# A change to a kernel

A Trainium2 kernel in Tile. Each change is traced through the code before it is run; then its result is given, and at the end why.

## The inputs

From the reference program:

~~~python
kernel_name = 'mk_prb_d1_jaxref_r4_2cd30c'
def setup_inputs(seed: int=0):
    np.random.seed(seed)
    _w = jnp.asarray
    def _L0_attn_setup():
        import jax, jax.numpy as jnp
        import numpy as np
        NUM_HEADS = 16
        HIDDEN = 256
        HEAD_DIM = HIDDEN // NUM_HEADS
        B, L = (1, 512)
        key = jax.random.key(seed)
        ks = jax.random.split(key, 5)
        scale = 1.0 / np.sqrt(HIDDEN)
        x = jax.random.normal(ks[0], (B, L, HIDDEN), dtype=jnp.float32)
        Wq = jax.random.normal(ks[1], (HIDDEN, HIDDEN), dtype=jnp.float32) * scale
        Wk = jax.random.normal(ks[2], (HIDDEN, HIDDEN), dtype=jnp.float32) * scale
        Wv = jax.random.normal(ks[3], (HIDDEN, HIDDEN), dtype=jnp.float32) * scale
        Wo = jax.random.normal(ks[4], (HIDDEN, HIDDEN), dtype=jnp.float32) * scale
        return {'x': x, 'Wq': Wq, 'Wk': Wk, 'Wv': Wv, 'Wo': Wo}
    _L0_attn_in = _L0_attn_setup()
    def _L0_ffn_setup():
        import jax, jax.numpy as jnp
        import numpy as np
        B, S, H, I, E, TOP_K = (1, 512, 256, 512, 8, 2)
        key = jax.random.key(seed)
        ks = jax.random.split(key, 6)
        x = jax.random.normal(ks[0], (B, S, H), dtype=jnp.float32)
        Wr = jax.random.normal(ks[1], (H, E), dtype=jnp.float32) * (1.0 / np.sqrt(H))
        br = jnp.zeros((E,), dtype=jnp.float32)
        W1 = jax.random.normal(ks[2], (E, H, I), dtype=jnp.float32) * (1.0 / np.sqrt(H))
        W3 = jax.random.normal(ks[3], (E, H, I), dtype=jnp.float32) * (1.0 / np.sqrt(H))
        W2 = jax.random.normal(ks[4], (E, I, H), dtype=jnp.float32) * (1.0 / np.sqrt(I))
        return {'x': x, 'Wr': Wr, 'br': br, 'W1': W1, 'W3': W3, 'W2': W2}
    _L0_ffn_in = _L0_ffn_setup()
    _d = {'L0_attn_x': _L0_attn_in['x'], 'L0_attn_Wq': _L0_attn_in['Wq'], 'L0_attn_Wk': _L0_attn_in['Wk'], 'L0_attn_Wv': _L0_attn_in['Wv'], 'L0_attn_Wo': _L0_attn_in['Wo'], 'L0_ffn_Wr': _L0_ffn_in['Wr'], 'L0_ffn_br': _L0_ffn_in['br'], 'L0_ffn_W1': _L0_ffn_in['W1'], 'L0_ffn_W3': _L0_ffn_in['W3'], 'L0_ffn_W2': _L0_ffn_in['W2']}
    _x0 = _d['L0_attn_x']
    _d['L0_attn_x'] = jax.random.normal(jax.random.fold_in(jax.random.key(seed), 1), (8, 1024, 256), dtype=_x0.dtype)
    del _x0
    return _d
~~~

## The kernel

This version passes the check below.

~~~python
from contextlib import ExitStack
import concourse.bass as bass
import concourse.tile as tile
from concourse import mybir
from concourse._compat import with_exitstack
from concourse.masks import make_identity
F32 = mybir.dt.float32
I32 = mybir.dt.int32
AF = mybir.ActivationFunctionType
ALU = mybir.AluOpType
AX = mybir.AxisListType
P = 128
HEADS = 16
HD = 16
HALF = P // HD
PAIR = 2 * HD
EPS_NORM = 1e-5
EPS_DEN = 1e-6
@with_exitstack
def tile_attention_moe(
    ctx: ExitStack,
    tc: tile.TileContext,
    x: bass.AP,
    wqT: bass.AP,
    wkT: bass.AP,
    wvT: bass.AP,
    woT: bass.AP,
    wr: bass.AP,
    br: bass.AP,
    w1: bass.AP,
    w3: bass.AP,
    w2: bass.AP,
    out: bass.AP,
):
    nc = tc.nc
    B, L, H = x.shape
    E, _, I = w1.shape
    KC = H // P
    IC = I // P
    TB = 512
    NCH = TB // P
    N = B * L
    NBLK = N // TB
    BLK_PER_SEQ = L // TB
    NT = N // P
    NS = 2 * NT
    assert NS == P
    NF = NS + E - 1
    NFP = NF + 1
    xf = x.flatten_outer_dims().rearrange("(t c p) h -> t p c h", p=P, c=NCH)
    of = out.flatten_outer_dims().rearrange("(t c p) h -> t p c h", p=P, c=NCH)
    const = ctx.enter_context(tc.tile_pool(name="const", bufs=1))
    dram = ctx.enter_context(tc.tile_pool(name="dram", bufs=1, space=bass.MemoryType.DRAM))
    xpool = ctx.enter_context(tc.tile_pool(name="xpool", bufs=3))
    one = ctx.enter_context(tc.tile_pool(name="one", bufs=1))
    two = ctx.enter_context(tc.tile_pool(name="two", bufs=2))
    three = ctx.enter_context(tc.tile_pool(name="three", bufs=3))
    four = ctx.enter_context(tc.tile_pool(name="four", bufs=4))
    ps_mm = ctx.enter_context(tc.tile_pool(name="ps_mm", bufs=4, space=bass.MemoryType.PSUM))
    ps_y = ctx.enter_context(tc.tile_pool(name="ps_y", bufs=2, space=bass.MemoryType.PSUM))
    ps_t = ctx.enter_context(tc.tile_pool(name="ps_t", bufs=2, space=bass.MemoryType.PSUM))
    xn_d = dram.tile([N, H], F32, name="xn_d")
    xnT_d = dram.tile([NBLK, P, KC * TB], F32, name="xnT_d")
    base_d = dram.tile([NBLK, P, NCH * H], F32, name="base_d")
    y_d = dram.tile([2 * N + P, H], F32, name="y_d")
    xn_f = xn_d.rearrange("(t c p) h -> t p c h", p=P, c=NCH)
    y_f = y_d[0 : 2 * N, :].rearrange("(j t c p) h -> j t p c h", p=P, c=NCH, j=2)
    def load_x(t, name="xb"):
        xb = xpool.tile([P, NCH, H], F32, tag="xb", name=f"{name}{t}")
        nc.sync.dma_start(out=xb, in_=xf[t])
        return xb
    xbs = {t: load_x(t) for t in range(2)}
    wq_sb = const.tile([P, KC, H], F32, name="wq_sb")
    wkv_sb = const.tile([P, KC, 2, H], F32, name="wkv_sb")
    wo_sb = const.tile([P, KC, H], F32, name="wo_sb")
    wr_sb = const.tile([P, KC, E], F32, name="wr_sb")
    br_sb = const.tile([P, E], F32, name="br_sb")
    nc.scalar.dma_start(out=wr_sb, in_=wr.rearrange("(k p) e -> p k e", p=P))
    nc.scalar.dma_start(out=br_sb, in_=br.partition_broadcast(P))
    nc.scalar.dma_start(out=wq_sb, in_=wqT.rearrange("(k p) o -> p k o", p=P))
    nc.scalar.dma_start(out=wkv_sb[:, :, 0, :], in_=wkT.rearrange("(k p) o -> p k o", p=P))
    nc.scalar.dma_start(out=wkv_sb[:, :, 1, :], in_=wvT.rearrange("(k p) o -> p k o", p=P))
    nc.scalar.dma_start(out=wo_sb, in_=woT.rearrange("(k p) o -> p k o", p=P))
    w13_sb = const.tile([P, E * 2 * KC * I], F32, name="w13_sb")
    w2_sb = const.tile([P, E * IC * H], F32, name="w2_sb")
    w13_v = w13_sb.rearrange("p (e s k i) -> p e s k i", e=E, s=2, k=KC)
    w2_v = w2_sb.rearrange("p (e c h) -> p e c h", e=E, c=IC)
    def load_expert(e):
        nc.scalar.dma_start(out=w13_v[:, e, 0], in_=w1[e].rearrange("(k p) i -> p k i", p=P))
        nc.scalar.dma_start(out=w13_v[:, e, 1], in_=w3[e].rearrange("(k p) i -> p k i", p=P))
        nc.scalar.dma_start(out=w2_v[:, e], in_=w2[e].rearrange("(c p) h -> p c h", p=P))
    ident = const.tile([P, P], F32, name="ident")
    make_identity(nc, ident)
    causal = const.tile([P, P], F32, name="causal")
    nc.gpsimd.memset(causal, 1.0)
    nc.gpsimd.affine_select(
        out=causal, in_=causal, pattern=[[1, P]], compare_op=ALU.is_ge,
        fill=0.0, base=0, channel_multiplier=-1,
    )
    before = const.tile([P, P], F32, name="before")
    nc.gpsimd.memset(before, 1.0)
    nc.gpsimd.affine_select(
        out=before, in_=before, pattern=[[1, P]], compare_op=ALU.is_ge,
        fill=0.0, base=-1, channel_multiplier=-1,
    )
    ones = const.tile([P, P], F32, name="ones")
    nc.gpsimd.memset(ones, 1.0)
    own = const.tile([P, HALF], F32, name="own")
    nc.gpsimd.memset(own, 1.0)
    nc.gpsimd.affine_select(
        out=own, in_=own, pattern=[[-HD, HALF]], compare_op=ALU.is_ge,
        fill=0.0, base=0, channel_multiplier=1,
    )
    nc.gpsimd.affine_select(
        out=own, in_=own, pattern=[[HD, HALF]], compare_op=ALU.is_ge,
        fill=0.0, base=HD - 1, channel_multiplier=-1,
    )
    def iota(name, n, step, base, mult):
        it = const.tile([P, n], F32, name=name)
        nc.gpsimd.iota(
            it, pattern=[[step, n]], base=base, channel_multiplier=mult,
            allow_small_or_imprecise_dtypes=True,
        )
        return it
    cols = iota("cols", NFP, 1, 0, 0)
    desc = iota("desc", E, -1, E, 0)
    spare = iota("spare", 1, 0, 2 * N + 1, 1)
    ids = iota("ids", NS, P, 1, 1)
    neg_half = const.tile([P, NCH], F32, name="neg_half")
    nc.gpsimd.memset(neg_half, -0.5)
    own4 = const.tile([P, 4], F32, name="own4")
    nc.vector.tensor_tensor(own4, own[:, 0:4], own[:, 4:8], ALU.add)
    heads = const.tile([P, P], F32, name="heads")
    nc.vector.tensor_copy(
        heads.rearrange("p (h d) -> p h d", d=HD), own.unsqueeze(2).to_broadcast([P, HALF, HD])
    )
    va = const.tile([P, NCH, HALF, 2, PAIR], F32, name="va")
    nc.gpsimd.memset(va, 0.0)
    causal_b = causal.unsqueeze(1).to_broadcast([P, 4, P])
    own_q = own4.unsqueeze(2).to_broadcast([P, 4, P])
    heads_b = heads.unsqueeze(1).to_broadcast([P, KC, P])
    lg_all = const.tile([P, NT, E], F32, name="lg_all")
    def norm_route(t, xb):
        st = two.tile([P, NCH, 6], F32, tag="st", name="st")
        mv = two.tile([P, NCH, 2], F32, tag="mv", name="mv")
        for c in range(NCH):
            nc.vector.bn_stats(st[:, c, :], xb[:, c, :])
            nc.vector.bn_aggr(mv[:, c, :], st[:, c, :])
        ve = two.tile([P, NCH], F32, tag="ve", name="ve")
        nc.vector.tensor_scalar(ve, mv[:, :, 1], EPS_NORM, None, ALU.add)
        rstd = two.tile([P, NCH], F32, tag="rstd", name="rstd")
        nc.gpsimd.tensor_tensor(rstd, ve, neg_half, ALU.pow)
        xn = two.tile([P, NCH, H], F32, tag="big", name="xn")
        for c in range(NCH):
            nc.vector.tensor_scalar(
                xn[:, c, :], xb[:, c, :], mv[:, c, 0:1], rstd[:, c : c + 1],
                ALU.subtract, ALU.mult,
            )
        nc.sync.dma_start(out=xn_f[t], in_=xn)
        xnT = two.tile([P, KC, TB], F32, tag="xnT", name="xnT")
        for k in range(KC):
            tp = ps_t.tile([P, TB], F32, tag="t", name="tp")
            for c in range(NCH):
                nc.tensor.transpose(
                    tp[:, bass.ts(c, P)], xn[:, c, bass.ts(k, P)], ident
                )
            nc.scalar.copy(xnT[:, k, :], tp)
        nc.sync.dma_start(out=xnT_d[t], in_=xnT.rearrange("p k l -> p (k l)"))
        lg_ps = ps_y.tile([P, NCH, E], F32, tag="y", name="lg_ps")
        for c in range(NCH):
            for k in range(KC):
                nc.tensor.matmul(
                    lg_ps[:, c, :], lhsT=xnT[:, k, bass.ts(c, P)], rhs=wr_sb[:, k, :],
                    start=(k == 0), stop=(k == KC - 1),
                )
        nc.vector.tensor_tensor(
            lg_all[:, bass.ts(t, NCH), :], lg_ps,
            br_sb.unsqueeze(1).to_broadcast([P, NCH, E]), ALU.add,
        )
    for t in range(NBLK):
        norm_route(t, xbs.pop(t))
        if t + 2 < NBLK:
            xbs[t + 2] = load_x(t + 2)
        if t % 2:
            load_expert(t // 2)
    def big(name):
        return two.tile([P, NS, E], F32, tag="big", name=name)
    hit = big("hit")
    desc_b = desc.unsqueeze(1).to_broadcast([P, NT, E])
    best = const.tile([P, 2, NT], F32, name="best")
    cand = big("cand")
    lg = lg_all
    for j in range(2):
        nc.vector.tensor_reduce(best[:, j], lg, op=ALU.max, axis=AX.X)
        same = cand[:, bass.ts(j, NT), :]
        nc.vector.tensor_tensor(
            same, lg, best[:, j].unsqueeze(2).to_broadcast([P, NT, E]), ALU.is_equal
        )
        nc.vector.tensor_tensor(same, same, desc_b, ALU.mult)
        first = two.tile([P, NT], F32, tag="first", name="first")
        nc.vector.tensor_reduce(first, same, op=ALU.max, axis=AX.X)
        nc.vector.tensor_tensor(
            hit[:, bass.ts(j, NT), :], desc_b, first.unsqueeze(2).to_broadcast([P, NT, E]),
            ALU.is_equal,
        )
        if j == 0:
            rest = two.tile([P, NT, E], F32, tag="act", name="rest")
            nc.vector.scalar_tensor_tensor(
                rest.rearrange("p t e -> p (t e)"),
                hit[:, 0:NT, :].rearrange("p t e -> p (t e)"), -3.0e38,
                lg.rearrange("p t e -> p (t e)"), ALU.mult, ALU.add,
            )
            lg = rest
    wt = const.tile([P, 2, NT], F32, name="wt")
    diff = two.tile([P, NT], F32, tag="first", name="diff")
    nc.vector.tensor_tensor(diff, best[:, 1], best[:, 0], ALU.subtract)
    ed = two.tile([P, NT], F32, tag="first", name="ed")
    nc.scalar.activation(ed, diff, AF.Exp)
    den2 = two.tile([P, NT], F32, tag="den2", name="den2")
    nc.vector.tensor_scalar(den2, ed, 1.0, None, ALU.add)
    nc.vector.reciprocal(wt[:, 0], den2)
    nc.vector.tensor_tensor(wt[:, 1], ed, wt[:, 0], ALU.mult)
    tot_ps = ps_y.tile([P, E], F32, tag="y", name="tot_ps")
    for e in range(E):
        nc.tensor.matmul(
            tot_ps[:, e : e + 1], lhsT=hit[:, :, e], rhs=ones[:, 0:1], start=True, stop=True
        )
    tot = one.tile([P, E], F32, tag="tot", name="tot")
    nc.vector.tensor_copy(tot, tot_ps)
    size_ps = ps_y.tile([P, E], F32, tag="y", name="size_ps")
    nc.tensor.matmul(size_ps, lhsT=ones, rhs=tot, start=True, stop=True)
    tiles_i = one.tile([P, E], I32, tag="tiles_i", name="tiles_i")
    nc.vector.tensor_scalar(tiles_i, size_ps, float(P - 1), None, ALU.add)
    nc.vector.tensor_scalar(tiles_i, tiles_i, 7, None, ALU.arith_shift_right)
    upto = const.tile([P, E], F32, name="upto")
    nc.vector.tensor_copy(upto, tiles_i)
    size_t = one.tile([P, E], F32, tag="size_t", name="size_t")
    nc.vector.tensor_copy(size_t, tiles_i)
    for e in range(1, E):
        nc.vector.tensor_tensor(
            upto[:, e : e + 1], upto[:, e - 1 : e], size_t[:, e : e + 1], ALU.add
        )
    start_at = one.tile([P, E], F32, tag="start_at", name="start_at")
    nc.vector.tensor_tensor(start_at, upto, size_t, ALU.subtract)
    nc.vector.tensor_scalar(start_at, start_at, float(P), None, ALU.mult)
    past = big("past")
    te = one.tile([P, NS + E], F32, tag="te", name="te")
    for a, b in ((0, NS), (NS, NFP)):
        n = b - a
        nc.vector.tensor_tensor(
            past[0:1, 0:n, :], cols[0:1, a:b].unsqueeze(2).to_broadcast([1, n, E]),
            upto[0:1, :].unsqueeze(1).to_broadcast([1, n, E]), ALU.is_ge,
        )
        nc.vector.tensor_reduce(te[0:1, a:b], past[0:1, 0:n, :], op=ALU.add, axis=AX.X)
    te_i = const.tile([P, NS + E], I32, name="te_i")
    nc.vector.tensor_scalar(te_i[0:1, 0:NFP], te[0:1, 0:NFP], float(E - 1), None, ALU.min)
    earlier = big("earlier")
    nc.vector.tensor_tensor(
        earlier, before.unsqueeze(2).to_broadcast([P, NS, E]),
        tot.unsqueeze(1).to_broadcast([P, NS, E]), ALU.mult,
    )
    place = one.tile([P, NS], F32, tag="s0", name="place")
    for s in range(2):
        part = bass.ts(s, NT)
        pos_ps = ps_mm.tile([P, NT, E], F32, tag="mm", name="pos_ps")
        flat = pos_ps.rearrange("p t e -> p (t e)")
        nc.tensor.matmul(
            flat, lhsT=before, rhs=hit[:, part, :].rearrange("p t e -> p (t e)"),
            start=True, stop=False,
        )
        nc.tensor.matmul(
            flat, lhsT=ones, rhs=earlier[:, part, :].rearrange("p t e -> p (t e)"),
            start=False, stop=True,
        )
        pos = two.tile([P, NT, E], F32, tag="act", name="pos")
        nc.vector.tensor_tensor(
            pos, pos_ps, start_at.unsqueeze(1).to_broadcast([P, NT, E]), ALU.add
        )
        nc.vector.tensor_tensor(pos, pos, hit[:, part, :], ALU.mult)
        nc.vector.tensor_reduce(place[:, part], pos, op=ALU.add, axis=AX.X)
    place_i = one.tile([P, NS], I32, tag="s1", name="place_i")
    nc.vector.tensor_copy(place_i, place)
    lo_i = one.tile([P, NS], I32, tag="s0", name="lo_i")
    nc.vector.tensor_scalar(lo_i, place_i, P - 1, None, ALU.bitwise_and)
    hi_i = one.tile([P, NS], I32, tag="s2", name="hi_i")
    nc.vector.tensor_scalar(hi_i, place_i, 7, None, ALU.arith_shift_right)
    lo = const.tile([P, NS], F32, name="lo")
    nc.vector.tensor_copy(lo, lo_i)
    hi = const.tile([P, NS], F32, name="hi")
    nc.vector.tensor_copy(hi, hi_i)
    def elu1(dst, z, n):
        neg = two.tile([P, TB], F32, tag="neg", name="neg")
        nc.scalar.activation(neg[:, :n], z, AF.Relu, scale=-1.0)
        nc.scalar.activation(neg[:, :n], neg[:, :n], AF.Exp, scale=-1.0)
        nc.vector.scalar_tensor_tensor(dst, z, 0.0, neg[:, :n], ALU.max, ALU.add)
    def own_v(c, a, b):
        pairs = va[:, c, a:b].rearrange("p g s d -> p g (s d)")
        return pairs.rearrange("p g (q d) -> p g q d", d=HD)[:, :, 0:4:3, :]
    sums = [None]
    def project(t, xnT):
        qT = one.tile([P, KC, TB], F32, tag="qT", name="qT")
        for o in range(KC):
            z = ps_mm.tile([P, TB], F32, tag="mm", name="zq")
            for k in range(KC):
                nc.tensor.matmul(
                    z, lhsT=wq_sb[:, k, bass.ts(o, P)], rhs=xnT[:, k, :],
                    start=(k == 0), stop=(k == KC - 1),
                )
            elu1(qT[:, o, :], z, TB)
        kn = one.tile([P, NCH, H], F32, tag="kn", name="kn")
        for c in range(NCH):
            z = ps_mm.tile([P, 2, H], F32, tag="mm", name="zkv")
            for k in range(KC):
                nc.tensor.matmul(
                    z.rearrange("p a h -> p (a h)"),
                    lhsT=xnT[:, k, bass.ts(c, P)],
                    rhs=wkv_sb[:, k].rearrange("p a h -> p (a h)"),
                    start=(k == 0), stop=(k == KC - 1),
                )
            elu1(kn[:, c, :], z[:, 0, :], H)
            nc.scalar.copy(
                own_v(c, 0, HALF), z[:, 1, :].rearrange("p (g s d) -> p g s d", d=HD, s=2)
            )
        kT = one.tile([P, KC, TB], F32, tag="kT", name="kT")
        upto_t = two.tile([P, KC], F32, tag="upto_t", name="upto_t")
        rden = one.tile([P, KC, TB], F32, tag="rden", name="rden")
        fresh = t % BLK_PER_SEQ == 0
        for o in range(KC):
            tp = ps_t.tile([P, TB], F32, tag="t", name="tp")
            for c in range(NCH):
                nc.tensor.transpose(
                    tp[:, bass.ts(c, P)], kn[:, c, bass.ts(o, P)], ident
                )
            nc.scalar.copy(kT[:, o, :], tp)
            ksum = two.tile([P, TB], F32, tag="neg", name="ksum")
            nc.vector.tensor_tensor_scan(
                ksum, ones[:, 0:1].to_broadcast([P, TB]), kT[:, o, :],
                0.0 if fresh else sums[0][:, o : o + 1], ALU.mult, ALU.add,
            )
            nc.vector.tensor_copy(upto_t[:, o : o + 1], ksum[:, TB - 1 : TB])
            nc.vector.tensor_tensor(ksum, qT[:, o, :], ksum, ALU.mult)
            den = ps_mm.tile([P, TB], F32, tag="mm", name="den")
            nc.tensor.matmul(den, lhsT=heads, rhs=ksum, start=True, stop=True)
            nc.vector.tensor_scalar(rden[:, o, :], den, EPS_DEN, None, ALU.max)
            nc.vector.reciprocal(rden[:, o, :], rden[:, o, :])
        sums[0] = upto_t
        return qT, kT, kn, rden
    state = [None]
    def scores(c, qT, kT, kn, first, last):
        span = bass.ts(c, P)
        s_sb = []
        for hh in range(KC):
            qm = two.tile([P, 4, P], F32, tag="qm", name="qm")
            nc.gpsimd.tensor_tensor(
                qm, qT[:, hh, span].unsqueeze(1).to_broadcast([P, 4, P]), own_q, ALU.mult
            )
            for g in range(2):
                rows = slice(64 * g, 64 * g + 64)
                s_ps = ps_mm.tile([P, 4, P], F32, tag="mm", name="s_ps")
                nc.tensor.matmul(
                    s_ps.rearrange("p h l -> p (h l)"), lhsT=kT[rows, hh, span],
                    rhs=qm[rows].rearrange("p h l -> p (h l)"), start=True, stop=True,
                )
                sm = four.tile([P, 4, P], F32, tag="s_sb", name="s_sb")
                nc.vector.tensor_tensor(sm, s_ps, causal_b, ALU.mult)
                s_sb.append(sm)
        before_c = state[0]
        if not last:
            kv_ps = ps_t.tile([P, KC, P], F32, tag="t", name="kv_ps")
            for hh in range(KC):
                nc.tensor.matmul(
                    kv_ps[:, hh, :], lhsT=kn[:, c, bass.ts(hh, P)],
                    rhs=own_v(c, 4 * hh, 4 * hh + 4), start=True, stop=True,
                )
            new = three.tile([P, KC, P], F32, tag="kv", name="kv")
            nc.vector.tensor_tensor(new, kv_ps, heads_b, ALU.mult)
            if not first:
                nc.vector.tensor_tensor(new, new, before_c, ALU.add)
            state[0] = new
        return s_sb, before_c
    def attend(c, xb, s_sb, before_c, qT, rden, first):
        span = bass.ts(c, P)
        o_ps = ps_t.tile([P, KC, P], F32, tag="t", name="o_ps")
        if not first:
            for hh in range(KC):
                nc.tensor.matmul(
                    o_ps[:, hh, :], lhsT=before_c[:, hh, :], rhs=qT[:, hh, span],
                    start=(hh == 0), stop=False, skip_group_check=True,
                )
        for hh in range(KC):
            for par in range(2):
                for r in range(4):
                    h = 2 * r + par
                    nc.tensor.matmul(
                        o_ps[32 * r : 32 * r + 32, hh, :],
                        lhsT=va[:, c, 4 * hh + r, par, :],
                        rhs=s_sb[2 * hh + h // 4][:, h % 4, :],
                        start=(first and par == 0), stop=(par == 1), skip_group_check=True,
                    )
        oT = two.tile([P, KC, P], F32, tag="oT", name="oT")
        nc.vector.tensor_tensor(oT, o_ps, rden[:, :, span], ALU.mult)
        a_ps = ps_y.tile([P, H], F32, tag="y", name="a_ps")
        for hh in range(2):
            nc.tensor.matmul(
                a_ps, lhsT=oT[:, hh, :], rhs=wo_sb[:, hh, :],
                start=(hh == 0), stop=(hh == 1),
            )
        nc.vector.tensor_tensor(xb[:, c, :], a_ps, xb[:, c, :], ALU.add)
    def attention_steps(t, done):
        xb = load_x(t, "xa")
        xnT = two.tile([P, KC, TB], F32, tag="xnT", name="xnT")
        nc.sync.dma_start(out=xnT.rearrange("p k l -> p (k l)"), in_=xnT_d[t])
        qT, kT, kn, rden = project(t, xnT)
        yield
        for c in range(NCH):
            first = t % BLK_PER_SEQ == 0 and c == 0
            last = t % BLK_PER_SEQ == BLK_PER_SEQ - 1 and c == NCH - 1
            parts = scores(c, qT, kT, kn, first, last)
            yield
            attend(c, xb, *parts, qT, rden, first)
            if c == NCH - 1:
                done(t, xb)
            yield
    def keep(t, xb):
        nc.sync.dma_start(out=base_d[t], in_=xb.rearrange("p c h -> p (c h)"))
    def ffn_front(j):
        xg = three.tile([P, H], F32, tag="xg", name="xg")
        nc.gpsimd.indirect_dma_start(
            out=xg, out_offset=None, in_=xn_d[:, :],
            in_offset=bass.IndirectOffsetOnAxis(ap=src_i[:, j : j + 1], axis=0),
        )
        e = nc.values_load(
            te_i[0:1, j : j + 1], engines=[mybir.EngineType.PE], min_val=0, max_val=E - 1,
            skip_runtime_bounds_check_because="a minimum with E - 1 of a count",
        )
        tp = ps_t.tile([P, KC, P], F32, tag="t", name="xg_t")
        for k in range(KC):
            nc.tensor.transpose(tp[:, k, :], xg[:, bass.ts(k, P)], ident)
        xgT = two.tile([P, KC, P], F32, tag="xgT", name="xgT")
        nc.scalar.copy(xgT, tp)
        gu = []
        for s in range(2):
            ps = ps_mm.tile([P, I], F32, tag="mm", name="gu_ps")
            for k in range(KC):
                nc.tensor.matmul(
                    ps, lhsT=xgT[:, k, :],
                    rhs=w13_sb[:, bass.ds(e * (2 * KC * I) + (s * KC + k) * I, I)],
                    start=(k == 0), stop=(k == KC - 1),
                )
            gu.append(ps)
        act = two.tile([P, I], F32, tag="act", name="act")
        nc.scalar.activation(act, gu[0], AF.Silu)
        nc.vector.tensor_tensor(act, gu[1], act, ALU.mult)
        return j, e, act
    def ffn_back(j, e, h):
        tp = ps_t.tile([P, IC, P], F32, tag="t", name="h_t")
        for i in range(IC):
            nc.tensor.transpose(tp[:, i, :], h[:, bass.ts(i, P)], ident)
        hT = two.tile([P, IC, P], F32, tag="hT", name="hT")
        nc.scalar.copy(hT, tp)
        y_ps = ps_y.tile([P, H], F32, tag="y", name="y_ps")
        for i in range(IC):
            nc.tensor.matmul(
                y_ps, lhsT=hT[:, i, :], rhs=w2_sb[:, bass.ds(e * (IC * H) + i * H, H)],
                start=(i == 0), stop=(i == IC - 1),
            )
        y = three.tile([P, H], F32, tag="y", name="y")
        nc.vector.tensor_copy(y, y_ps)
        nc.gpsimd.indirect_dma_start(
            out=y_d[:, :],
            out_offset=bass.IndirectOffsetOnAxis(ap=dst_i[:, j : j + 1], axis=0),
            in_=y, in_offset=None,
        )
    def combine(t, xb):
        for j in range(2):
            y = two.tile([P, NCH, H], F32, tag="big", name="yc")
            nc.sync.dma_start(out=y, in_=y_f[j, t])
            for c in range(NCH):
                T = t * NCH + c
                nc.vector.scalar_tensor_tensor(
                    xb[:, c, :], y[:, c, :], wt[:, j, T : T + 1], xb[:, c, :],
                    ALU.mult, ALU.add,
                )
        nc.sync.dma_start(out=of[t], in_=xb)
    def fetch_combine(t):
        xb = xpool.tile([P, NCH, H], F32, tag="xb", name="xc")
        nc.sync.dma_start(out=xb.rearrange("p c h -> p (c h)"), in_=base_d[t])
        combine(t, xb)
    steps = attention_steps(0, keep)
    sm_ps = ps_y.tile([P, NFP], F32, tag="y", name="sm_ps")
    for T in range(NS):
        if T % 15 == 0:
            next(steps)
        row = three.tile([P, P], F32, tag="xg", name="row")
        nc.gpsimd.tensor_scalar(row, cols[:, 0:P], lo[:, T : T + 1], None, ALU.is_equal)
        col = three.tile([P, NFP], F32, tag="y", name="col")
        nc.vector.tensor_scalar(
            col, cols, hi[:, T : T + 1], ids[:, T : T + 1], ALU.is_equal, ALU.mult
        )
        nc.tensor.matmul(sm_ps, lhsT=row, rhs=col, start=(T == 0), stop=(T == NS - 1))
    for _ in steps:
        pass
    slot = one.tile([P, NFP], F32, tag="s0", name="slot")
    nc.vector.tensor_scalar(slot, sm_ps, -1.0, None, ALU.add)
    dst_f = one.tile([P, NFP], F32, tag="s1", name="dst_f")
    nc.vector.tensor_scalar(dst_f, slot, 0.0, spare[:, 0:1], ALU.is_lt, ALU.mult)
    dst_i = const.tile([P, NFP], I32, name="dst_i")
    nc.vector.tensor_tensor(dst_i, dst_f, slot, ALU.add)
    src_f = one.tile([P, NFP], F32, tag="s2", name="src_f")
    nc.vector.tensor_scalar(src_f, slot, float(N), -float(N), ALU.is_ge, ALU.mult)
    nc.vector.tensor_tensor(src_f, src_f, slot, ALU.add)
    src_i = const.tile([P, NFP], I32, name="src_i")
    nc.vector.tensor_scalar(src_i, src_f, 0.0, None, ALU.max)
    LAST = 3
    STEPS = 1 + 2 * NCH
    held = {}
    todo = [
        (t, k) for t in range(1, NBLK - LAST) for k in range(STEPS)
    ]
    made = 0
    waiting = None
    for n, (t, k) in enumerate(todo):
        if k == 0:
            steps = attention_steps(t, keep)
        next(steps)
        if k == STEPS - 1:
            for _ in steps:
                pass
        while made < NF and made < (n + 1) * NF / len(todo):
            new = ffn_front(made)
            if waiting:
                ffn_back(*waiting)
            waiting = new
            made += 1
    ffn_back(*waiting)
    fetched = 0
    for t in range(NBLK - LAST, NBLK):
        steps = attention_steps(t, combine)
        for k in range(STEPS):
            next(steps)
            n = (t - NBLK + LAST) * STEPS + k + 1
            while fetched < NBLK - LAST and fetched < n * (NBLK - LAST) / 15:
                fetch_combine(fetched)
                fetched += 1
        for _ in steps:
            pass
_OUT = ((8, 1024, 256), "float32")
def kernel(**inputs):
    import numpy as _np
    import concourse.bacc as _bacc
    import concourse.tile as _tile
    from concourse import mybir as _mybir
    from concourse.bass_utils import run_bass_kernel_spmd as _run
    given = {
        "x": inputs["L0_attn_x"],
        "wqT": _np.asarray(inputs["L0_attn_Wq"]).T,
        "wkT": _np.asarray(inputs["L0_attn_Wk"]).T,
        "wvT": _np.asarray(inputs["L0_attn_Wv"]).T,
        "woT": _np.asarray(inputs["L0_attn_Wo"]).T,
        "wr": inputs["L0_ffn_Wr"],
        "br": inputs["L0_ffn_br"],
        "w1": inputs["L0_ffn_W1"],
        "w3": inputs["L0_ffn_W3"],
        "w2": inputs["L0_ffn_W2"],
    }
    nc = _bacc.Bacc("TRN2", target_bir_lowering=False, num_devices=1)
    arrays, args = {}, []
    for name, a in given.items():
        a = _np.ascontiguousarray(a)
        arrays[f"in_{name}_dram"] = a
        args.append(nc.dram_tensor(f"in_{name}_dram", a.shape, _mybir.dt.from_np(a.dtype), kind="ExternalInput").ap())
    shape, dtype = _OUT
    args.append(nc.dram_tensor("out_0_dram", shape, _mybir.dt.from_np(_np.dtype(dtype)), kind="ExternalOutput").ap())
    with _tile.TileContext(nc) as tc:
        tile_attention_moe(tc, *args)
    r = _run(nc, [arrays], core_ids=[0])
    return r.results[0]["out_0_dram"]
~~~

## The check

Each version is built for the chip and then run in the instruction-level simulator with its race detector on. The run must end, and the outputs must be finite and agree with the reference within bounds. A version can fail by a data race, a semaphore race, a deadlock, NaN or inf, wrong values, a read of memory that it has not written, or a refusal by the build. The simulator fills memory that was never written with NaN and refuses most reads of bytes that still belong to an earlier tile. Tile gives a tile its slot at its first write; tiles of one tag take their slots in the order in which the code first writes them, while other ready work may be reordered; a deadlock over slots is found when the kernel is built.

## Change 1, to the kernel above

~~~diff
--- before.py
+++ after.py
@@ -47,29 +47,30 @@
     assert NS == P
     NF = NS + E - 1
     NFP = NF + 1
+    ROW = H + 2
     xf = x.flatten_outer_dims().rearrange("(t c p) h -> t p c h", p=P, c=NCH)
     of = out.flatten_outer_dims().rearrange("(t c p) h -> t p c h", p=P, c=NCH)
     const = ctx.enter_context(tc.tile_pool(name="const", bufs=1))
     dram = ctx.enter_context(tc.tile_pool(name="dram", bufs=1, space=bass.MemoryType.DRAM))
     xpool = ctx.enter_context(tc.tile_pool(name="xpool", bufs=3))
     one = ctx.enter_context(tc.tile_pool(name="one", bufs=1))
+    big = ctx.enter_context(tc.tile_pool(name="big", bufs=1))
     two = ctx.enter_context(tc.tile_pool(name="two", bufs=2))
     three = ctx.enter_context(tc.tile_pool(name="three", bufs=3))
     four = ctx.enter_context(tc.tile_pool(name="four", bufs=4))
     ps_mm = ctx.enter_context(tc.tile_pool(name="ps_mm", bufs=4, space=bass.MemoryType.PSUM))
     ps_y = ctx.enter_context(tc.tile_pool(name="ps_y", bufs=2, space=bass.MemoryType.PSUM))
     ps_t = ctx.enter_context(tc.tile_pool(name="ps_t", bufs=2, space=bass.MemoryType.PSUM))
-    xn_d = dram.tile([N, H], F32, name="xn_d")
+    xs_d = dram.tile([NF * P + P, ROW], F32, name="xs_d")
+    acc_d = dram.tile([N + P, H], F32, name="acc_d")
     xnT_d = dram.tile([NBLK, P, KC * TB], F32, name="xnT_d")
-    base_d = dram.tile([NBLK, P, NCH * H], F32, name="base_d")
-    y_d = dram.tile([2 * N + P, H], F32, name="y_d")
-    xn_f = xn_d.rearrange("(t c p) h -> t p c h", p=P, c=NCH)
-    y_f = y_d[0 : 2 * N, :].rearrange("(j t c p) h -> j t p c h", p=P, c=NCH, j=2)
-    def load_x(t, name="xb"):
+    acc_f = acc_d[0:N, :].rearrange("(t c p) h -> t p c h", p=P, c=NCH)
+    slots_f = xs_d[N * 2 : NF * P, :].rearrange("(s p) w -> p s w", p=P)
+    def load_x(t, source, name="xb"):
         xb = xpool.tile([P, NCH, H], F32, tag="xb", name=f"{name}{t}")
-        nc.sync.dma_start(out=xb, in_=xf[t])
+        nc.sync.dma_start(out=xb, in_=source[t])
         return xb
-    xbs = {t: load_x(t) for t in range(2)}
+    xbs = {t: load_x(t, xf) for t in range(2)}
     wq_sb = const.tile([P, KC, H], F32, name="wq_sb")
     wkv_sb = const.tile([P, KC, 2, H], F32, name="wkv_sb")
     wo_sb = const.tile([P, KC, H], F32, name="wo_sb")
@@ -81,14 +82,9 @@
     nc.scalar.dma_start(out=wkv_sb[:, :, 0, :], in_=wkT.rearrange("(k p) o -> p k o", p=P))
     nc.scalar.dma_start(out=wkv_sb[:, :, 1, :], in_=wvT.rearrange("(k p) o -> p k o", p=P))
     nc.scalar.dma_start(out=wo_sb, in_=woT.rearrange("(k p) o -> p k o", p=P))
-    w13_sb = const.tile([P, E * 2 * KC * I], F32, name="w13_sb")
+    xn_all = big.tile([P, NT, ROW], F32, tag="w13", name="xn_all")
     w2_sb = const.tile([P, E * IC * H], F32, name="w2_sb")
-    w13_v = w13_sb.rearrange("p (e s k i) -> p e s k i", e=E, s=2, k=KC)
     w2_v = w2_sb.rearrange("p (e c h) -> p e c h", e=E, c=IC)
-    def load_expert(e):
-        nc.scalar.dma_start(out=w13_v[:, e, 0], in_=w1[e].rearrange("(k p) i -> p k i", p=P))
-        nc.scalar.dma_start(out=w13_v[:, e, 1], in_=w3[e].rearrange("(k p) i -> p k i", p=P))
-        nc.scalar.dma_start(out=w2_v[:, e], in_=w2[e].rearrange("(c p) h -> p c h", p=P))
     ident = const.tile([P, P], F32, name="ident")
     make_identity(nc, ident)
     causal = const.tile([P, P], F32, name="causal")
@@ -124,8 +120,15 @@
         return it
     cols = iota("cols", NFP, 1, 0, 0)
     desc = iota("desc", E, -1, E, 0)
-    spare = iota("spare", 1, 0, 2 * N + 1, 1)
-    ids = iota("ids", NS, P, 1, 1)
+    number = const.tile([P, NT], I32, name="number")
+    nc.gpsimd.iota(number, pattern=[[P, NT]], base=0, channel_multiplier=1)
+    row = iota("row", 1, 0, 0, 1)
+    beyond = iota("beyond", 1, 0, NF * P, 1)
+    empty = const.tile([P, ROW], F32, name="empty")
+    nc.gpsimd.memset(empty, 0.0)
+    nc.gpsimd.iota(empty.bitcast(I32)[:, H + 1 : ROW], pattern=[[0, 1]], base=N, channel_multiplier=1)
+    nc.scalar.dma_start(out=slots_f, in_=empty.unsqueeze(1).to_broadcast([P, E - 1, ROW]))
+    nc.scalar.dma_start(out=acc_d[N : N + P, :], in_=empty[:, 0:H])
     neg_half = const.tile([P, NCH], F32, name="neg_half")
     nc.gpsimd.memset(neg_half, -0.5)
     own4 = const.tile([P, 4], F32, name="own4")
@@ -150,13 +153,12 @@
         nc.vector.tensor_scalar(ve, mv[:, :, 1], EPS_NORM, None, ALU.add)
         rstd = two.tile([P, NCH], F32, tag="rstd", name="rstd")
         nc.gpsimd.tensor_tensor(rstd, ve, neg_half, ALU.pow)
-        xn = two.tile([P, NCH, H], F32, tag="big", name="xn")
+        xn = xn_all[:, bass.ts(t, NCH), :]
         for c in range(NCH):
             nc.vector.tensor_scalar(
-                xn[:, c, :], xb[:, c, :], mv[:, c, 0:1], rstd[:, c : c + 1],
+                xn[:, c, 0:H], xb[:, c, :], mv[:, c, 0:1], rstd[:, c : c + 1],
                 ALU.subtract, ALU.mult,
             )
-        nc.sync.dma_start(out=xn_f[t], in_=xn)
         xnT = two.tile([P, KC, TB], F32, tag="xnT", name="xnT")
         for k in range(KC):
             tp = ps_t.tile([P, TB], F32, tag="t", name="tp")
@@ -165,7 +167,7 @@
                     tp[:, bass.ts(c, P)], xn[:, c, bass.ts(k, P)], ident
                 )
             nc.scalar.copy(xnT[:, k, :], tp)
-        nc.sync.dma_start(out=xnT_d[t], in_=xnT.rearrange("p k l -> p (k l)"))
+        nc.scalar.dma_start(out=xnT_d[t], in_=xnT.rearrange("p k l -> p (k l)"))
         lg_ps = ps_y.tile([P, NCH, E], F32, tag="y", name="lg_ps")
         for c in range(NCH):
             for k in range(KC):
@@ -180,15 +182,13 @@
     for t in range(NBLK):
         norm_route(t, xbs.pop(t))
         if t + 2 < NBLK:
-            xbs[t + 2] = load_x(t + 2)
-        if t % 2:
-            load_expert(t // 2)
-    def big(name):
+            xbs[t + 2] = load_x(t + 2, xf)
+    def full(name):
         return two.tile([P, NS, E], F32, tag="big", name=name)
-    hit = big("hit")
+    hit = full("hit")
     desc_b = desc.unsqueeze(1).to_broadcast([P, NT, E])
     best = const.tile([P, 2, NT], F32, name="best")
-    cand = big("cand")
+    cand = full("cand")
     lg = lg_all
     for j in range(2):
         nc.vector.tensor_reduce(best[:, j], lg, op=ALU.max, axis=AX.X)
@@ -243,7 +243,7 @@
     start_at = one.tile([P, E], F32, tag="start_at", name="start_at")
     nc.vector.tensor_tensor(start_at, upto, size_t, ALU.subtract)
     nc.vector.tensor_scalar(start_at, start_at, float(P), None, ALU.mult)
-    past = big("past")
+    past = full("past")
     te = one.tile([P, NS + E], F32, tag="te", name="te")
     for a, b in ((0, NS), (NS, NFP)):
         n = b - a
@@ -254,7 +254,7 @@
         nc.vector.tensor_reduce(te[0:1, a:b], past[0:1, 0:n, :], op=ALU.add, axis=AX.X)
     te_i = const.tile([P, NS + E], I32, name="te_i")
     nc.vector.tensor_scalar(te_i[0:1, 0:NFP], te[0:1, 0:NFP], float(E - 1), None, ALU.min)
-    earlier = big("earlier")
+    earlier = full("earlier")
     nc.vector.tensor_tensor(
         earlier, before.unsqueeze(2).to_broadcast([P, NS, E]),
         tot.unsqueeze(1).to_broadcast([P, NS, E]), ALU.mult,
@@ -278,16 +278,33 @@
         )
         nc.vector.tensor_tensor(pos, pos, hit[:, part, :], ALU.mult)
         nc.vector.tensor_reduce(place[:, part], pos, op=ALU.add, axis=AX.X)
-    place_i = one.tile([P, NS], I32, tag="s1", name="place_i")
+    place_i = const.tile([P, NS], I32, name="place_i")
     nc.vector.tensor_copy(place_i, place)
-    lo_i = one.tile([P, NS], I32, tag="s0", name="lo_i")
-    nc.vector.tensor_scalar(lo_i, place_i, P - 1, None, ALU.bitwise_and)
-    hi_i = one.tile([P, NS], I32, tag="s2", name="hi_i")
-    nc.vector.tensor_scalar(hi_i, place_i, 7, None, ALU.arith_shift_right)
-    lo = const.tile([P, NS], F32, name="lo")
-    nc.vector.tensor_copy(lo, lo_i)
-    hi = const.tile([P, NS], F32, name="hi")
-    nc.vector.tensor_copy(hi, hi_i)
+    end = one.tile([P, E], F32, tag="end", name="end")
+    nc.vector.tensor_tensor(end, start_at, size_ps, ALU.add)
+    limit = one.tile([P, E], F32, tag="limit", name="limit")
+    nc.vector.tensor_scalar(limit, upto, float(P), None, ALU.mult)
+    fill = one.tile([P, E], F32, tag="fill", name="fill")
+    nc.vector.tensor_scalar(fill, end, row[:, 0:1], None, ALU.add)
+    over = one.tile([P, E], F32, tag="over", name="over")
+    nc.vector.tensor_tensor(over, fill, limit, ALU.is_ge)
+    rest_s = one.tile([P, E], F32, tag="rest_s", name="rest_s")
+    nc.vector.tensor_scalar(rest_s, fill, -1.0, beyond[:, 0:1], ALU.mult, ALU.add)
+    nc.vector.tensor_tensor(rest_s, rest_s, over, ALU.mult)
+    fill_i = const.tile([P, E], I32, name="fill_i")
+    nc.vector.tensor_tensor(fill_i, fill, rest_s, ALU.add)
+    nc.vector.tensor_copy(xn_all.bitcast(I32)[:, :, H + 1], number)
+    def to_slots(index, rows):
+        ins = nc.gpsimd.indirect_dma_start(
+            out=xs_d[:, :], out_offset=bass.IndirectOffsetOnAxis(ap=index, axis=0),
+            in_=rows, in_offset=None,
+        )
+        tc.declare_no_dep(ins.ins, group="slots", reason="all slots differ")
+        tc.add_to_no_dep_group("slots", ins.ins)
+    def place_tokens(j, T):
+        if T % 16 == 0:
+            nc.vector.tensor_copy(xn_all[:, T : T + 16, H], wt[:, j, T : T + 16])
+        to_slots(place_i[:, j * NT + T : j * NT + T + 1], xn_all[:, T, :])
     def elu1(dst, z, n):
         neg = two.tile([P, TB], F32, tag="neg", name="neg")
         nc.scalar.activation(neg[:, :n], z, AF.Relu, scale=-1.0)
@@ -378,7 +395,7 @@
                 nc.vector.tensor_tensor(new, new, before_c, ALU.add)
             state[0] = new
         return s_sb, before_c
-    def attend(c, xb, s_sb, before_c, qT, rden, first):
+    def attend(c, xb, added, s_sb, before_c, qT, rden, first):
         span = bass.ts(c, P)
         o_ps = ps_t.tile([P, KC, P], F32, tag="t", name="o_ps")
         if not first:
@@ -405,45 +422,58 @@
                 a_ps, lhsT=oT[:, hh, :], rhs=wo_sb[:, hh, :],
                 start=(hh == 0), stop=(hh == 1),
             )
-        nc.vector.tensor_tensor(xb[:, c, :], a_ps, xb[:, c, :], ALU.add)
-    def attention_steps(t, done):
-        xb = load_x(t, "xa")
+        if added:
+            nc.vector.tensor_tensor(xb[:, c, :], a_ps, xb[:, c, :], ALU.add)
+        else:
+            nc.vector.tensor_copy(xb[:, c, :], a_ps)
+    def attention_steps(t, source, done):
+        xb = None
         xnT = two.tile([P, KC, TB], F32, tag="xnT", name="xnT")
         nc.sync.dma_start(out=xnT.rearrange("p k l -> p (k l)"), in_=xnT_d[t])
         qT, kT, kn, rden = project(t, xnT)
         yield
+        if source is not None:
+            xb = load_x(t, source, "xa")
+        else:
+            xb = xpool.tile([P, NCH, H], F32, tag="xb", name=f"at{t}")
         for c in range(NCH):
             first = t % BLK_PER_SEQ == 0 and c == 0
             last = t % BLK_PER_SEQ == BLK_PER_SEQ - 1 and c == NCH - 1
             parts = scores(c, qT, kT, kn, first, last)
             yield
-            attend(c, xb, *parts, qT, rden, first)
+            attend(c, xb, source is not None, *parts, qT, rden, first)
             if c == NCH - 1:
                 done(t, xb)
             yield
     def keep(t, xb):
-        nc.sync.dma_start(out=base_d[t], in_=xb.rearrange("p c h -> p (c h)"))
-    def ffn_front(j):
-        xg = three.tile([P, H], F32, tag="xg", name="xg")
-        nc.gpsimd.indirect_dma_start(
-            out=xg, out_offset=None, in_=xn_d[:, :],
-            in_offset=bass.IndirectOffsetOnAxis(ap=src_i[:, j : j + 1], axis=0),
-        )
+        nc.sync.dma_start(out=acc_f[t], in_=xb)
+    def accumulate(t, at):
+        nc.gpsimd.dma_start(out=acc_f[t], in_=at, accum_op=ALU.add)
+    def finish(t, xb):
+        nc.sync.dma_start(out=of[t], in_=xb)
+    xg = {}
+    xgT = {}
+    hs = {}
+    def ffn_load(j):
+        xg[j] = four.tile([P, ROW], F32, tag="xg", name="xg")
+        nc.sync.dma_start(out=xg[j], in_=xs_d[bass.ts(j, P), :])
+    def ffn_turn(j):
+        tp = ps_t.tile([P, KC, P], F32, tag="t", name="xg_t")
+        for k in range(KC):
+            nc.tensor.transpose(tp[:, k, :], xg[j][:, bass.ts(k, P)], ident)
+        xgT[j] = two.tile([P, KC, P], F32, tag="xgT", name="xgT")
+        nc.scalar.copy(xgT[j], tp)
+    def ffn_hidden(j):
         e = nc.values_load(
             te_i[0:1, j : j + 1], engines=[mybir.EngineType.PE], min_val=0, max_val=E - 1,
             skip_runtime_bounds_check_because="a minimum with E - 1 of a count",
         )
-        tp = ps_t.tile([P, KC, P], F32, tag="t", name="xg_t")
-        for k in range(KC):
-            nc.tensor.transpose(tp[:, k, :], xg[:, bass.ts(k, P)], ident)
-        xgT = two.tile([P, KC, P], F32, tag="xgT", name="xgT")
-        nc.scalar.copy(xgT, tp)
         gu = []
         for s in range(2):
             ps = ps_mm.tile([P, I], F32, tag="mm", name="gu_ps")
             for k in range(KC):
                 nc.tensor.matmul(
-                    ps, lhsT=xgT[:, k, :],
+                    ps, lhsT=xgT[j][:, k, :],
                     rhs=w13_sb[:, bass.ds(e * (2 * KC * I) + (s * KC + k) * I, I)],
                     start=(k == 0), stop=(k == KC - 1),
                 )
@@ -451,13 +481,17 @@
         act = two.tile([P, I], F32, tag="act", name="act")
         nc.scalar.activation(act, gu[0], AF.Silu)
         nc.vector.tensor_tensor(act, gu[1], act, ALU.mult)
-        return j, e, act
-    def ffn_back(j, e, h):
+        hs[j] = e, act
+    def ffn_turn_hidden(j):
+        e, act = hs[j]
         tp = ps_t.tile([P, IC, P], F32, tag="t", name="h_t")
         for i in range(IC):
-            nc.tensor.transpose(tp[:, i, :], h[:, bass.ts(i, P)], ident)
+            nc.tensor.transpose(tp[:, i, :], act[:, bass.ts(i, P)], ident)
         hT = two.tile([P, IC, P], F32, tag="hT", name="hT")
         nc.scalar.copy(hT, tp)
+        hs[j] = e, hT
+    def ffn_out(j):
+        e, hT = hs.pop(j)
         y_ps = ps_y.tile([P, H], F32, tag="y", name="y_ps")
         for i in range(IC):
             nc.tensor.matmul(
@@ -465,85 +499,68 @@
                 start=(i == 0), stop=(i == IC - 1),
             )
         y = three.tile([P, H], F32, tag="y", name="y")
-        nc.vector.tensor_copy(y, y_ps)
+        tokens = xg.pop(j)
+        nc.vector.tensor_scalar(y, y_ps, tokens[:, H : H + 1], None, ALU.mult)
         nc.gpsimd.indirect_dma_start(
-            out=y_d[:, :],
-            out_offset=bass.IndirectOffsetOnAxis(ap=dst_i[:, j : j + 1], axis=0),
-            in_=y, in_offset=None,
-        )
-    def combine(t, xb):
-        for j in range(2):
-            y = two.tile([P, NCH, H], F32, tag="big", name="yc")
-            nc.sync.dma_start(out=y, in_=y_f[j, t])
-            for c in range(NCH):
-                T = t * NCH + c
-                nc.vector.scalar_tensor_tensor(
-                    xb[:, c, :], y[:, c, :], wt[:, j, T : T + 1], xb[:, c, :],
-                    ALU.mult, ALU.add,
-                )
-        nc.sync.dma_start(out=of[t], in_=xb)
-    def fetch_combine(t):
-        xb = xpool.tile([P, NCH, H], F32, tag="xb", name="xc")
-        nc.sync.dma_start(out=xb.rearrange("p c h -> p (c h)"), in_=base_d[t])
-        combine(t, xb)
-    steps = attention_steps(0, keep)
-    sm_ps = ps_y.tile([P, NFP], F32, tag="y", name="sm_ps")
-    for T in range(NS):
-        if T % 15 == 0:
-            next(steps)
-        row = three.tile([P, P], F32, tag="xg", name="row")
-        nc.gpsimd.tensor_scalar(row, cols[:, 0:P], lo[:, T : T + 1], None, ALU.is_equal)
-        col = three.tile([P, NFP], F32, tag="y", name="col")
-        nc.vector.tensor_scalar(
-            col, cols, hi[:, T : T + 1], ids[:, T : T + 1], ALU.is_equal, ALU.mult
-        )
-        nc.tensor.matmul(sm_ps, lhsT=row, rhs=col, start=(T == 0), stop=(T == NS - 1))
-    for _ in steps:
-        pass
-    slot = one.tile([P, NFP], F32, tag="s0", name="slot")
-    nc.vector.tensor_scalar(slot, sm_ps, -1.0, None, ALU.add)
-    dst_f = one.tile([P, NFP], F32, tag="s1", name="dst_f")
-    nc.vector.tensor_scalar(dst_f, slot, 0.0, spare[:, 0:1], ALU.is_lt, ALU.mult)
-    dst_i = const.tile([P, NFP], I32, name="dst_i")
-    nc.vector.tensor_tensor(dst_i, dst_f, slot, ALU.add)
-    src_f = one.tile([P, NFP], F32, tag="s2", name="src_f")
-    nc.vector.tensor_scalar(src_f, slot, float(N), -float(N), ALU.is_ge, ALU.mult)
-    nc.vector.tensor_tensor(src_f, src_f, slot, ALU.add)
-    src_i = const.tile([P, NFP], I32, name="src_i")
-    nc.vector.tensor_scalar(src_i, src_f, 0.0, None, ALU.max)
-    LAST = 3
+            out=acc_d[:, :],
+            out_offset=bass.IndirectOffsetOnAxis(ap=tokens.bitcast(I32)[:, H + 1 : ROW], axis=0),
+            in_=y, in_offset=None, compute_op=ALU.add,
+        )
+    def ffn_step(j):
+        if j + 3 < NF:
+            ffn_load(j + 3)
+        if j < NF:
+            ffn_hidden(j)
+        if j + 1 < NF:
+            ffn_turn(j + 1)
+        if j > 0:
+            ffn_out(j - 1)
+        if j < NF:
+            ffn_turn_hidden(j)
+    FIRST, LAST = 5, 2
     STEPS = 1 + 2 * NCH
-    held = {}
-    todo = [
-        (t, k) for t in range(1, NBLK - LAST) for k in range(STEPS)
-    ]
+    for t in range(FIRST, NBLK - LAST):
+        nc.sync.dma_start(out=acc_f[t], in_=xf[t])
+    for e in range(E):
+        nc.sync.dma_start(out=w2_v[:, e], in_=w2[e].rearrange("(c p) h -> p c h", p=P))
+    for e in range(E):
+        to_slots(fill_i[:, e : e + 1], empty)
+    todo = [(j, T) for j in range(2) for T in range(NT)]
+    placed = n = 0
+    for t in range(FIRST):
+        for _ in attention_steps(t, xf, keep):
+            n += 1
+            while placed < NS and placed < n * NS / ((FIRST - 1) * STEPS):
+                place_tokens(*todo[placed])
+                placed += 1
+    w13_sb = big.tile([P, E * 2 * KC * I], F32, tag="w13", name="w13_sb")
+    w13_v = w13_sb.rearrange("p (e s k i) -> p e s k i", e=E, s=2, k=KC)
+    for e in range(E):
+        nc.scalar.dma_start(out=w13_v[:, e, 0], in_=w1[e].rearrange("(k p) i -> p k i", p=P))
+        nc.sync.dma_start(out=w13_v[:, e, 1], in_=w3[e].rearrange("(k p) i -> p k i", p=P))
+    for j in range(3):
+        ffn_load(j)
+    ffn_turn(0)
+    todo = [(t, k) for t in range(FIRST, NBLK - LAST) for k in range(STEPS)]
     made = 0
-    waiting = None
     for n, (t, k) in enumerate(todo):
         if k == 0:
-            steps = attention_steps(t, keep)
+            steps = attention_steps(t, None, accumulate)
         next(steps)
         if k == STEPS - 1:
             for _ in steps:
                 pass
         while made < NF and made < (n + 1) * NF / len(todo):
-            new = ffn_front(made)
-            if waiting:
-                ffn_back(*waiting)
-            waiting = new
+            ffn_step(made)
             made += 1
-    ffn_back(*waiting)
-    fetched = 0
+    ffn_step(NF)
+    copied = n = 0
     for t in range(NBLK - LAST, NBLK):
-        steps = attention_steps(t, combine)
-        for k in range(STEPS):
-            next(steps)
-            n = (t - NBLK + LAST) * STEPS + k + 1
-            while fetched < NBLK - LAST and fetched < n * (NBLK - LAST) / 15:
-                fetch_combine(fetched)
-                fetched += 1
-        for _ in steps:
-            pass
+        for _ in attention_steps(t, acc_f, finish):
+            n += 1
+            while copied < NBLK - LAST and copied < 2 * n:
+                nc.sync.dma_start(out=of[copied], in_=acc_f[copied])
+                copied += 1
 _OUT = ((8, 1024, 256), "float32")
 def kernel(**inputs):
     import numpy as _np
~~~

### Trace

1. Hunks in order.
- `ROW = H + 2` = 258; new pool `big`, bufs 1. `xn_d`, `base_d`, `y_d` go; `xs_d` [17408, 258] and `acc_d` [8320, 256] come; `slots_f` is rows 16384..17279 of `xs_d`.
- `xn_all` [128, 64, 258] under tag `w13`; `load_expert` goes.
- New constants `number`, `row`, `beyond`, `empty`; `empty` is copied to `slots_f` and to `acc_d[N:N+P]`.
- `norm_route` writes `xn_all[..., 0:H]`; the `xnT_d` store moves to the scalar queue; `big` becomes `full`.
- `place_i` moves to `const`; `end`, `limit`, `fill`, `over`, `rest_s`, `fill_i`; `to_slots` scatters into `xs_d` in the no-dependency group `slots`; `place_tokens`.
- `attend` adds or copies; `keep`, `accumulate`, `finish`.
- The expert work splits into five functions; `xg` moves to pool `four`; results are scatter-added into `acc_d`.
- New schedule, `FIRST, LAST = 5, 2`; `w13_sb` shares tag `w13`.

2. SBUF bytes per partition. `w13`: max(66048, 65536) = 66048. `const`: wq 2048, wkv 4096, wo 2048, w2 32768, va 8192, lg_all 2048, five [P,P] masks 2560, empty 1056, cols, te_i, place_i, best, wt, number and small tiles about 3500: about 58 KB. `xpool` 12288. `one`: 16384 plus about 1400. `two`: twice (big 4096, xnT 4096, act 2048, neg 2048, qm 2048, hT 2048, oT 1024, xgT 1024, small 700), about 38300. `three`: 3 × 2048 = 6144. `four`: 4 × (2048 + 1056) = 12416. The total is about 211 KB, 206 KiB, within 5 KiB of the roughly 208 KiB usable.

3. The same sum in bytes, each tile rounded to 32. `const`: 2048 + 4096 + 2048 + 64 + 32 + 32768 + 2560 + 32 (own) + 544 + 32 + 256 + 32 + 32 + 1056 + 32 + 32 + 8192 + 2048 + 512 + 512 + 32 + 544 + 512 + 32 = 58048. `one`: 16384 + 544 + 512 + 9 × 32 = 17728. `two`: 18432 + 96 + 32 + 32 + 32 + 256 + 256 + 32 = 19168, twice 38336. Sum: 66048 + 58048 + 12288 + 17728 + 38336 + 6144 + 12416 = 211008 against about 212,800. It fits by about 1.8 KiB. The passing version comes to about 212 KB on the same count, so the change does not grow the total.

4. Are all rows of `xs_d` that `ffn_load` reads written? Let the experts take U = `upto[7]` tiles, 128 ≤ U ≤ 135. Token rows fill `start_at[e]` to `end[e]`-1. `fill = end + p`; where `fill < limit` it covers the padding, at most 127 rows. Elsewhere `fill_i = fill + (beyond - fill)` = 17280 + p ≤ 17407, inside 17408 rows. Rows from U·128 to 17279 lie in `slots_f`, since U ≥ 128. Every row of tiles 0..134 has a writer. All 258 columns are written too: column H by `place_tokens`, column H+1 from `number`.

5. Does the prefill of `slots_f` collide with the scatters? It is outside the group `slots` and writes the same DRAM tile, so Tile orders the scatters after it.

6. Do scatters inside the group overlap? The lines are `tc.declare_no_dep(ins.ins, group="slots", reason="all slots differ")` and `for e in range(E): to_slots(fill_i[:, e : e + 1], empty)`. Take expert e with padding g_e = `limit - end`, 0..127. Partitions p ≥ g_e go to row 17280 + p. Partition 127 has `fill = end + 127 ≥ limit` for every expert, because g_e ≤ 127. All eight fill DMAs therefore write row 17407 of `xs_d`, whatever the routing. With paddings near 64, rows from about 17344 upward are shared by several of them. The stated reason is false for these eight.

7. Is there any order among the eight? The first finds the group empty and waits on the prefill. Each later one declares no dependency on the members before it. Their inputs `empty` and `fill_i` are only read, so no other edge joins them. They are issued back to back from GpSimd. The Trainium skill, DMA: Bandwidth & Descriptors, states that a later descriptor on the same queue and engine may finish its write before an earlier one, and that only a wait on the completion semaphore orders two DMAs. This is an unordered write after write to rows 17280..17407. The bytes are equal, `empty[p]` each time, and `ffn_load` stops at row 17279, so values are unharmed. The accesses still conflict. The body of `declare_no_dep` is not printed, nor how finely the detector resolves indirect writes; resolved by row or by whole tensor, the overlap exists.

8. Does the group also drop the edges on `xn_all`? The copy of `wt[:, 1, 0:16]` into column H is not a group member, so it follows the j = 0 scatters that read those rows. The j = 1 scatters then follow that copy. The token places are distinct and disjoint from the padding. Pace: `n * 128 / 36` reaches 128 at n = 36 of 45 yields, so all 128 scatters are issued before `w13_sb` claims the slot, and the release of `xn_all` needs nothing from later work.

9. Accumulation into `acc_d`. Blocks 0..4 get x plus attention from `keep`; blocks 5..13 get x by the DRAM copy and attention by `accumulate`. The scatter-adds name `acc_d[:, :]` outside any group and are serialised. Indices in one DMA are distinct: a token meets an expert once, and an empty row at tile partition q carries N + p with p = q minus a fixed offset, or p = q for prefilled rows. A tile holds only one kind of empty row, because the fill covers all its padding.

10. Blocks 14 and 15. The initial copy is `for t in range(FIRST, NBLK - LAST)`, that is t = 5..13. `keep` covers 0..4. Rows 7168..8191 of `acc_d` have no writer before the `ffn_out` calls add into them. The accumulate reads never-written DRAM, which holds NaN, and the sum stays NaN. `attention_steps(t, acc_f, finish)` loads those rows, adds attention and stores them to `of[14]`, `of[15]`. The x term for these blocks is missing as well. This fault is certain on every schedule and gives NaN, or a flagged read of unwritten memory.

11. Slots. `xg` has four slots: `ffn_step(j)` writes `ffn_load(j+3)` first, into the slot of xg[j-1], released by `ffn_out(j-1)` later in the same step. That call needs hT[j-1], a `y` slot and `acc_d` order. The load waits for that slot, and `ffn_out(j-1)` needs nothing that depends on the load. `xgT`, `act`, `hT` each hold at most two live tiles. No cycle forms.

12. Ranking. The fill scatters run right after routing, well before `ffn_out(0)`, and row 17407 is shared on any input, so the race of steps 6 and 7 is met first. If the detector does not report it, step 10's fault follows. The version should fail, most likely on the data race.

Verdict before the run: it fails with a data race (chance of passing: 2 in 100).

### Result

The version failed with a data race.

~~~text
RaceCondition: Single-core race (core 0)
WRITE(xs_d_87) without proper synchronization with prior op WRITE(xs_d_87) that updates DMASW0_49 to 16, but this WRITE only waited on DMASW0_49 >= 0. Both are SDMA packets (numbered per (queue, engine) ring, over the whole run, in the order their producers registered them): prior is packet #0 on SWDGE queue 0 (qPoolDynamic) engine 11; current is packet #1 on SWDGE queue 0 (qPoolDynamic) engine 11: same ring (engine 11), but no packet from #0 up to (not including) #1 carries DMB or WB, and a bit on the later packet itself orders nothing before it. Remedy: DMB or WB on the earlier packet (or on [cut]
Prior Instruction I-964 :  PL DMACopy wait:S[DVE_49]>=274 out=[dt.float32@xs_d_87_set:[[258, 17408], [1, 258]]] in=[dt.float32@empty_134_set:[[258, 128], [1, 258]], dt.int32@fill_i_942_set:[[8, 128], [1, 1]], R[Pool_last_index_962]] queue=qPoolDynamic mode=Copy oob_is_err=True cce_op=AluOpType.bypass single_packet=False ant_dge_precooked=False  update:S[DMASW0_49]+=16
Current Instruction I-967 :  PL DMACopy out=[dt.float32@xs_d_87_set:[[258, 17408], [1, 258]]] in=[dt.float32@empty_134_set:[[258, 128], [1, 258]], dt.int32@fill_i_942_set+1:[[8, 128], [1, 1]], R[Pool_last_index_965]] queue=qPoolDynamic mode=Copy oob_is_err=True cce_op=AluOpType.bypass single_packet=False ant_dge_precooked=False  update:S[DMASW1_49]+=16
~~~

## Trying a fix

Steps 6 and 7 found this: I-964 and I-967 are fills 0 and 1 (`fill_i_942_set`, then `+1`), both writing spill rows of `xs_d_87`; I-967 waited only for `DMASW0_49 >= 0`. Each expert needs its own 128 spill rows. Step 10's unwritten blocks 14 and 15 are mended too.

~~~diff
--- before.py
+++ after.py
@@ -62,5 +62,5 @@
     ps_y = ctx.enter_context(tc.tile_pool(name="ps_y", bufs=2, space=bass.MemoryType.PSUM))
     ps_t = ctx.enter_context(tc.tile_pool(name="ps_t", bufs=2, space=bass.MemoryType.PSUM))
-    xs_d = dram.tile([NF * P + P, ROW], F32, name="xs_d")
+    xs_d = dram.tile([NF * P + E * P, ROW], F32, name="xs_d")
     acc_d = dram.tile([N + P, H], F32, name="acc_d")
     xnT_d = dram.tile([NBLK, P, KC * TB], F32, name="xnT_d")
@@ -124,5 +124,5 @@
     nc.gpsimd.iota(number, pattern=[[P, NT]], base=0, channel_multiplier=1)
     row = iota("row", 1, 0, 0, 1)
-    beyond = iota("beyond", 1, 0, NF * P, 1)
+    beyond = iota("beyond", E, P, NF * P, 1)
     empty = const.tile([P, ROW], F32, name="empty")
     nc.gpsimd.memset(empty, 0.0)
@@ -290,5 +290,5 @@
     nc.vector.tensor_tensor(over, fill, limit, ALU.is_ge)
     rest_s = one.tile([P, E], F32, tag="rest_s", name="rest_s")
-    nc.vector.tensor_scalar(rest_s, fill, -1.0, beyond[:, 0:1], ALU.mult, ALU.add)
+    nc.vector.tensor_tensor(rest_s, beyond, fill, ALU.subtract)
     nc.vector.tensor_tensor(rest_s, rest_s, over, ALU.mult)
     fill_i = const.tile([P, E], I32, name="fill_i")
@@ -520,5 +520,5 @@
     FIRST, LAST = 5, 2
     STEPS = 1 + 2 * NCH
-    for t in range(FIRST, NBLK - LAST):
+    for t in range(FIRST, NBLK):
         nc.sync.dma_start(out=acc_f[t], in_=xf[t])
     for e in range(E):
~~~

Expert e now spills to 17280 + 128e + p, at most 18303 of 18304 rows, so all rows written in group `slots` differ. `beyond` grows from 4 to 32 bytes, which its rounded slot already holds. Blocks 14 and 15 start from x before any scatter-add. The open risk is how the detector and the group treat the 128 token scatters and the later `ffn_load` reads; the reported engine 11 rather than 0 likely points to row resolution. Chance of passing: 72 in 100.

The patched version passed the check.

The run confirms that spill rows of their own for each expert satisfy the detector while the 136 scatters stay in group `slots`; the patched version was not run on a chip. The patch cures the fault for the check and gives up only 896 more rows of `xs_d`. "Each expert needs its own 128 spill rows" is too strong: taking the eight fills out of the group would also order them. No run tested the `acc_d` hunk alone.

## Why change 1 failed

A no-dependency group is sound only if its members' writes never meet, or if something else orders those that do. Two unordered DMA writes to one row conflict even when their bytes agree, and the Trainium skill, DMA: Bandwidth & Descriptors, leaves only the completion semaphore to order them. Before the change the kernel had no such group, so Tile ordered its scatters into `y_d`. On a chip the shared rows would have received the same `empty[p]` from every fill, and `ffn_load` stops short of them.

On a chip. Only the checker objects to this; by the code and the pages no harm to the result on a chip follows (not run).

The trace in hindsight. The forecast before the first run was right. Steps 6 and 7 decided it. The passing run also bears on step 7's open doubt: the token scatters and fills still name all of `xs_d` and stay in the group, so the detector objects to the rows that are shared, not to the whole tensor.

Step 3's "The passing version comes to about 212 KB" is a little high: the same count gives 211040 bytes, about 211 KB, 32 more than the changed version.

Step 10's fault follows from the code but was not reached in the failing run; the patched version does not have it, since its copy covers blocks 14 and 15.

To carry over. When scatters are placed in a no-dependency group on the claim that their rows differ, compute the indices of every member, including the spare rows that unused partitions are sent to. One spare row shared by two members with nothing else to order them is an unordered write, even when the bytes are equal and never read.
